# A change to a kernel

A Trainium2 kernel in raw Bass. Each change is traced through the code before it is run; then its result is given, and at the end why.

## The inputs

From the reference program:

~~~python
kernel_name = 'mk_cond_resid_d4_seqx_r8_019a22'
~~~

The reference program's inputs, by name, type and shape:

~~~text
x: float32 [32, 32, 512]
itok_B_0_15: int32 [32]
itok_Bx16_0_63: int32 [32, 16]
itok_B_207_1644: int32 [32]
itok_B_0_30: int32 [32]
itok_B_0_7: int32 [32]
L0_cond_weight: float32 [16, 512, 512]
L1_cond_Wq: float32 [4096, 512]
L1_cond_Wk: float32 [1024, 512]
L1_cond_Wv: float32 [1024, 512]
L1_cond_Wo: float32 [512, 4096]
L1_cond_q_norm_w: float32 [128]
L1_cond_k_norm_w: float32 [128]
L1_cond_k_cache: float32 [64, 32, 8, 128]
L1_cond_v_cache: float32 [64, 32, 8, 128]
L2_cond_weights: float32 [32, 32, 32]
L3_cond_W: float32 [512, 512]
L3_cond_Wr: float32 [8, 512]
L3_cond_A: float32 [8, 16, 512]
L3_cond_B: float32 [8, 512, 16]
~~~

## The kernel

This version passes the check below. Parts that the changes do not touch are left out, as marked.

~~~python
from contextlib import ExitStack
import numpy as np
import concourse.bass as bass
from concourse import mybir
F32 = mybir.dt.float32
F32R = mybir.dt.float32r
I32 = mybir.dt.int32
U32 = mybir.dt.uint32
ALU = mybir.AluOpType
ACT = mybir.ActivationFunctionType
AX_X = mybir.AxisListType.X
SP_ENGINE = mybir.EngineType.SP
P = 128
NB, SEQ, HID = 32, 32, 512
D, HQ, HK = 128, 32, 8
G = HQ // HK
PAGES, PSIZE, NPP = 64, 32, 16
L = NPP * PSIZE
KEYS = L + SEQ
NCH = L // P + 1
TB = P // SEQ
NT = NB // TB
KC = HID // P
QKV_BLOCKS = (HQ + 2 * HK) * D // HID
QK_BLOCKS = (HQ + HK) * D // HID
Q_BLOCKS = HQ * D // HID
QK_ROW = QK_BLOCKS * P
Q_COLS = Q_BLOCKS * P
SLOTS = NPP + 1
E, R = 8, 16
ER = E * R
SCALE = 1.0 / float(np.sqrt(D))
EPS = 1e-6
LANG_BIAS = 5.0
SCALING = 2.0
MASKED = -1e30
C_IDENT, C_FREQ, C_KEY, C_EXPERT, C_TOKEN = 0, P, P + D // 2, P + D // 2 + L, P + D // 2 + L + E
C_ALL = C_TOKEN + 1
TURN_A = 6.28125
TURN_B = float(np.round((2 * np.pi - TURN_A) * 2.0**21) / 2.0**21)
TURN_C = float(np.float32(2 * np.pi - TURN_A - TURN_B))
ROUND = 1.5 * 2.0**23
SIN_LIMIT = 3.1415925
def after_start(value):
    return not isinstance(value, int) or value > 0
def build(nc, x_tok, x_feat, adapter, pages, lens, subject, language, w0, wqkv, wo, kcache, vcache,
          q_w, k_w, w2, w3, a3, b3, consts, out):
    qk_dram = nc.dram_tensor("qk_scratch", (NB, D, QK_ROW), F32).ap()
    v_dram = nc.dram_tensor("v_scratch", (NB * SEQ, HK * D), F32).ap()
    o_dram = nc.dram_tensor("o_scratch", (NB, D, HQ * SEQ), F32).ap()
    x1_dram = nc.dram_tensor("x1_scratch", (NB * SEQ, HID), F32).ap()
    ctx = ExitStack()
    stage_a, stage_b, stage_c = ExitStack(), ExitStack(), ExitStack()
    with ctx:
        def sem(name):
            return ctx.enter_context(nc.semaphore(name))
        def keep(name, shape, dt=F32):
            return ctx.enter_context(nc.sbuf_tensor(name, shape, dt))
# ... lines 59 to 66 left out
        pages_all = keep("pages_all", [P, NB * NPP], I32)
# ... lines 68 to 72 left out
        def sa(name, shape, dt=F32):
            return stage_a.enter_context(nc.sbuf_tensor(name, shape, dt))
        def pa(name):
            return stage_a.enter_context(nc.psum_tensor(name, [P, HID], F32))
# ... lines 77 to 79 left out
        x1 = sa("x1", [P, 2, HID])
        w_raw = sa("w_raw", [P, 2, KC * HID])
# ... lines 82 to 84 left out
        staged = sa("staged", [P, 2, HID])
# ... lines 86 to 103 left out
        x1t_ps, _ = pa("x1t_ps"), pa("unused_ps")
        proj_ps = [pa(f"proj_ps{i}") for i in range(2)]
        stage_a.close()
        def sb(name, shape, dt=F32):
            return stage_b.enter_context(nc.sbuf_tensor(name, shape, dt))
        kt = sb("kt", [P, 2, SLOTS, HK * PSIZE])
        vt = sb("vt", [P, 2, NCH, HK * D])
        q_raw = sb("q_raw", [P, 2, Q_COLS])
# ... lines 112 to 122 left out
        s_ps = stage_b.enter_context(nc.psum_tensor("s_ps", [P, 2 * HID], F32))
        pt_ps = [stage_b.enter_context(nc.psum_tensor(f"pt_ps{i}", [P, 2 * HID], F32)) for i in range(2)]
        o_ps = [stage_b.enter_context(nc.psum_tensor(f"o_ps{i}", [P, HID], F32)) for i in range(2)]
        stage_b.close()
        SPLIT = (SLOTS + 1) // 2 * PSIZE
        scores_ps = s_ps[:, HID - SPLIT:HID - SPLIT + KEYS]
        def sc(name, shape, dt=F32):
            return stage_c.enter_context(nc.sbuf_tensor(name, shape, dt))
# ... lines 131 to 153 left out
        acc = [stage_c.enter_context(nc.psum_tensor(f"acc{i}", [P, HID], F32)) for i in range(NT)]
        stage_c.close()
        def gated_ps(t):
            return acc[NT - 2 + t // 4][:, t % 4 * P:(t % 4 + 1) * P]
        s_const = sem("s_const")
        s_l0in = [sem(f"s_l0in{i}") for i in range(2)]
        s_x1out = sem("s_x1out")
        s_wraw = [sem(f"s_wraw{i}") for i in range(2)]
        s_stored = [sem(f"s_stored{i}") for i in range(2)]
        s_vstored = [sem(f"s_vstored{i}") for i in range(2)]
        s_index = sem("s_index")
        s_table = sem("s_table")
        s_angle = sem("s_angle")
        s_trig = sem("s_trig")
        s_l0 = sem("s_l0")
        s_x1 = sem("s_x1")
        s_x1turn = sem("s_x1turn")
        s_x1hi = sem("s_x1hi")
        s_x1lo = sem("s_x1lo")
        s_whi = sem("s_whi")
        s_wlo = sem("s_wlo")
        s_proj = sem("s_proj")
        s_square = sem("s_square")
        s_cross = sem("s_cross")
# ... lines 178 to 182 left out
        s_staged = sem("s_staged")
        s_blank = sem("s_blank")
        s_q = [sem(f"s_q{i}") for i in range(2)]
        s_k = [sem(f"s_k{i}") for i in range(2)]
# ... lines 187 to 225 left out
        N_CONST = 8
        QK_UNITS, UNITS = QK_BLOCKS * NT, QKV_BLOCKS * NT
        BODY = 2 * NT
        PAIRS, TP = NB * HK, TB * HK
        K_DMAS = NPP + 1
        Q_SPLITS = (3, 4)
        HEADS = 2 * G
        def last_sequence(t, n):
            return isinstance(t, int) and TB * t + n // HK + 1 >= NB
        block = ctx.enter_context(nc.Block())
        @block.sync
        def _(sp):
# ... lines 238 to 240 left out
            sp.dma_start(lens_all[:, :], lens.partition_broadcast(P)).then_inc(s_const, 16)
            sp.dma_start(pages_all[:, :], pages.partition_broadcast(P)).then_inc(s_const, 16)
            sp.dma_start(lang_all[:, :], language.partition_broadcast(P)).then_inc(s_const, 16)
            sp.dma_start(qk_w[:, 0, :], q_w.partition_broadcast(P)).then_inc(s_const, 16)
            sp.dma_start(qk_w[:, 1, :], k_w.partition_broadcast(P)).then_inc(s_const, 16)
            sp.wait_ge(s_const, 16 * N_CONST)
            for t in range(NT):
                c = t % 2
                if t >= 2:
                    sp.wait_ge(s_l0, t - 1)
                    sp.wait_ge(s_x1, t - 1)
                sp.dma_start(x0t[:, c], x_feat[:, :, t * P:(t + 1) * P]).then_inc(s_l0in[c], 16)
                sp.dma_start(x0[:, c], x_tok[t * P:(t + 1) * P, :]).then_inc(s_l0in[c], 16)
                for b in range(TB):
                    a = sp.value_load(adapter_sb[0:1, TB * t + b:TB * t + b + 1], min_val=0,
                                      max_val=w0.shape[0] - 1)
                    sp.dma_start(w0_sb[:, c, b], w0[bass.ds(a, 1)].rearrange("o p c n -> (o p) c n"))\
                      .then_inc(s_l0in[c], 16)
                if t < 2:
                    sp.dma_start(w_raw[:, t], wqkv[t]).then_inc(s_wraw[t], 16)
                if t >= 1:
                    sp.wait_ge(s_x1, t)
                    sp.dma_start(x1_dram[(t - 1) * P:t * P, :], x1[:, (t - 1) % 2]).then_inc(s_x1out, 16)
            sp.wait_ge(s_x1, NT)
            sp.dma_start(x1_dram[(NT - 1) * P:NT * P, :], x1[:, (NT - 1) % 2]).then_inc(s_x1out, 16)
            def load_w(j, c):
                sp.wait_ge(s_wlo, j - 1)
                sp.dma_start(w_raw[:, c:c + 1], wqkv[bass.ds(j, 1)].rearrange("o p n -> p o n"))\
                  .then_inc(s_wraw[c], 16)
            def load_new(b, c):
                qk = qk_dram[bass.ds(b, 1)].rearrange("o d n -> (o d) n")
                sp.dma_start(q_raw[:, c], qk[:, 0:Q_COLS]).then_inc(s_q[c], 16)
                sp.dma_start(kt[:, c, NPP], qk[:, Q_COLS:]).then_inc(s_k[c], 16)
            def load_pages(b, c, with_new=False):
                _, page = nc.values_load_multi_w_load_instructions(
                    pages_all[0:1, bass.ds(b * NPP, NPP)], engines=[SP_ENGINE], min_val=0,
                    max_val=PAGES - 1)
                if with_new:
                    load_new(b, c)
                for j in range(NPP):
                    sp.dma_start(kt[:, c, j], kcache[bass.ds(page[j], 1)].rearrange("o d n -> (o d) n"))\
                      .then_inc(s_k[c], 16)
            load_w(2, 0)
            sp.wait_ge(s_l0, NT)
            load_pages(0, 0)
            load_pages(1, 1)
            def units(i):
                for n in range(BODY):
                    t, c = n % NT, n % 2
                    sp.wait_ge(s_staged, BODY * i + n + 1)
                    dst = qk_dram[TB * t:TB * t + TB, :, bass.ds((2 * i + n // NT) * P, P)]
                    sp.dma_start(dst.rearrange("b d n -> d b n"),
                                 staged[:, c].rearrange("d (b n) -> d b n", b=TB))\
                      .then_inc(s_stored[c], 16)
                    if n == 1:
                        load_w(2 * i + 3, 1)
                    if n == NT + 1 and not (isinstance(i, int) and 2 * i + 4 >= QKV_BLOCKS):
                        load_w(2 * i + 4, 0)
            with sp.Fori(0, QK_BLOCKS // 2 - 1) as i:
                units(i)
            units(QK_BLOCKS // 2 - 1)
            def load_new_v(b, c):
                sp.dma_start(vt[0:SEQ, c, NCH - 1], v_dram[bass.ds(b * SEQ, SEQ), :]).then_inc(s_vnew[c], 16)
            for u in range(QK_UNITS, UNITS):
                t, h, c = u % NT, u // NT - QK_BLOCKS, u % 2
                sp.wait_ge(s_square, u + 1)
                sp.dma_start(v_dram[t * P:(t + 1) * P, h * HID:(h + 1) * HID], square[:, c])\
                  .then_inc(s_vstored[c], 16)
                if u == QK_UNITS + 4:
                    for c in range(2):
                        sp.wait_ge(s_stored[c], 16 * QK_UNITS // 2)
                    sp.wait_ge(s_wlo, QKV_BLOCKS)
                    load_new(0, 0)
                    load_new(1, 1)
            for c in range(2):
                sp.wait_ge(s_vstored[c], 16 * (UNITS - QK_UNITS) // 2)
            load_new_v(0, 0)
            load_new_v(1, 1)
            def store_o(b, c):
                sp.wait_ge(s_o, HK * (b + 1))
                sp.dma_start(o_dram[bass.ds(b, 1)].rearrange("o d n -> (o d) n"),
                             o_sb[:, c].rearrange("d k n -> d (k n)")).then_inc(s_ostored[c], 16)
            def tile(t):
                for m in range(TB):
                    b, c = TB * t + m, m % 2
                    if isinstance(t, int) and b < 2:
                        continue
                    sp.wait_ge(s_klo, HK * (b - 1))
                    load_pages(b, c, with_new=True)
                    store_o(b - 2, c)
                    sp.wait_ge(s_pv, HK * (b - 1))
                    load_new_v(b, c)
# ... lines 333 to 335 left out
            def load_wo(k, c):
                sp.dma_start(wo_raw[c][:, :, :], wo[:, bass.ds(k * G, G), :]).then_inc(s_oin[c], 16)
            def load_heads(k, c):
                sp.dma_start(o_raw[c][:, :, :], o_dram[:, :, bass.ds(k * P, P)].rearrange("b d n -> d b n"))\
                  .then_inc(s_oin[c], 16)
# ... lines 341 to 343 left out
            load_wo(0, 0)
            for half in range(2):
                ks = slice(half * HK // 2, (half + 1) * HK // 2)
                sp.wait_ge(s_o, HK * (NB - 1) + ks.stop)
                sp.dma_start(o_dram[NB - 1, :, ks.start * P:ks.stop * P],
                             o_sb[:, 1, ks].rearrange("d k n -> d (k n)")).then_inc(s_ostored[1], 16)
                if half == 0:
                    sp.wait_ge(s_ostored[0], 16 * NB // 2)
                    sp.wait_ge(s_ostored[1], 16 * NB // 2)
                    load_heads(0, 0)
            sp.wait_ge(s_ostored[1], 16 * (NB // 2 + 1))
            load_wo(1, 1)
            load_heads(1, 1)
            sp.dma_start(w3_sb[:, :, :], w3).then_inc(s_late, 16)
            sp.dma_start(a3_sb[:, :, :], a3).then_inc(s_late, 16)
            sp.dma_start(b3_sb[:, :], b3).then_inc(s_late, 16)
            sp.wait_ge(s_x1out, 16 * NT)
            sp.dma_start(res1[:, :, :], x1_dram.rearrange("(t p) n -> p t n", p=P)).then_inc(s_late, 16)
            sp.wait_ge(s_w2blank, 1)
            for t in range(NT):
                _, subj = nc.values_load_multi_w_load_instructions(
                    subject_sb[0:1, t * TB:(t + 1) * TB], engines=[SP_ENGINE], min_val=0,
                    max_val=w2.shape[0] - 1)
                for b in range(TB):
                    q = slice(SEQ * b, SEQ * b + SEQ)
                    sp.dma_start(w2_sb[q, t, q], w2[bass.ds(subj[b], 1)].rearrange("o c d -> (o c) d"))\
                      .then_inc(s_late2, 16)
            with sp.Fori(1, HK // 2) as i:
                for c in range(2):
                    sp.wait_ge(s_olo, HEADS * (i - 1) + G * (c + 1))
# ... lines 374 to 380 left out
        def _(pool):
            pool.memset(minus_half[:, :], -0.5)
            def rows_of(b):
                pool.tensor_copy(v_now[:, :], v_rows[:, bass.ds(b * (NCH - 1), NCH - 1)])
                pool.drain()
            def gather(c, j):
                pool.indirect_dma_start(vt[:, c, j], None, vcache,
                                        bass.IndirectOffsetOnAxis(ap=v_now[:, j:j + 1], axis=0))\
                    .then_inc(s_v[c], 16)
            def units(i):
                for n in range(BODY):
                    u, c, r = BODY * i + n, n % 2, n % 4
                    pool.wait_ge(s_cross, u + 1)
                    pool.wait_ge(s_sumsq, u + 1)
                    pool.tensor_tensor(straight[:, r], straight[:, r], crossed[:, c], ALU.add)\
                        .then_inc(s_rot, 1)
                    pool.tensor_scalar(meansq[:, r], sumsq[:, r], 1.0 / D, EPS, ALU.mult, ALU.add)
                    pool.drain()
                    pool.tensor_tensor(rstd[:, r], meansq[:, r], minus_half[:, :], ALU.pow)\
                        .then_inc(s_rstd, 1)
            pool.wait_ge(s_index, 1)
            pool.wait_ge(s_x1lo, NT)
            pool.wait_ge(s_x1out, 16 * NT)
            for c in range(2):
                if c == 1:
                    pool.wait_ge(s_v[0], 16 * (NCH - 1))
                rows_of(c)
                for j in range(NCH - 1):
                    gather(c, j)
            with pool.Fori(0, QK_BLOCKS // 2) as i:
                units(i)
            def tile(t):
                for n in range(TP):
                    p, r = TP * t + n, n % 4
                    m = n // HK + 1
                    j = n % HK - (HK - NCH + 1)
                    fetch = not (isinstance(t, int) and TB * t + m in (1, NB))
                    if fetch and j == -1:
                        pool.wait_ge(s_v[(m + 1) % 2], 16 * (NCH - 1) * (2 * t + (m + 1) // 2))
                    if fetch and j == 0:
                        pool.wait_ge(s_pv, HK * (TB * t + m - 1))
                    pool.wait_ge(s_inv, p + 1)
                    pool.tensor_tensor(probs[:, r, 0:KEYS], probs[:, r, 0:KEYS],
                                       inverse[:, r:r + 1].to_broadcast([P, KEYS]), ALU.mult)\
                        .then_inc(s_norm, 1)
                    if fetch and j == -1:
                        rows_of(TB * t + m)
                    if fetch and j >= 0:
                        gather(m % 2, j)
            tile(0)
            with pool.Fori(1, NT - 1) as t:
                tile(t)
            tile(NT - 1)
        @block.scalar
        def _(act):
            act.wait_ge(s_angle, 1)
            act.activation(straight[:, 0], reduced[0], ACT.Sin).then_inc(s_trig, 1)
            act.activation(straight[:, 1], reduced[1], ACT.Sin).then_inc(s_trig, 1)
            act.activation(straight[:, 2], reduced[1], ACT.Sin, scale=-1.0).then_inc(s_trig, 1)
            def split_w(j, c, landed):
                act.wait_ge(s_wraw[c], 16 * landed)
                if after_start(NT * (j - 1)):
                    act.wait_ge(s_proj, NT * (j - 1))
                act.activation(w_hi[:, c], w_raw[:, c], ACT.Copy).then_inc(s_whi, 1)
            for t in range(NT):
                act.wait_ge(s_x1turn, t + 1)
                act.activation(x1t_hi[:, :, t * P:(t + 1) * P],
                               x1t_ps[:, :].rearrange("p (c n) -> p c n", c=KC), ACT.Copy)\
                   .then_inc(s_x1hi, 1)
                if t == 0:
                    split_w(0, 0, 1)
            def scale(u, n):
                act.wait_ge(s_rstd, u + 1)
                if after_start(u - 1):
                    act.wait_ge(s_turned, u - 1)
                for g in range(G):
                    last = act.activation(rotated[:, n % 2, g * D:(g + 1) * D],
                                          straight[:, n % 4, g * D:(g + 1) * D], ACT.Copy,
                                          scale=rstd[:, n % 4, g:g + 1])
                last.then_inc(s_scaled, 1)
            def stage(u, n, rounds):
                if after_start(rounds):
                    act.wait_ge(s_stored[n % 2], 16 * rounds)
                act.wait_ge(s_turned, u + 1)
                act.activation(staged[:, n % 2].rearrange("d (b g s) -> d g b s", b=TB, g=G),
                               turn_ps[n % 2][:, :].rearrange("d (g b s) -> d g b s", b=TB, g=G),
                               ACT.Copy).then_inc(s_staged, 1)
            def units(i):
                first, last = isinstance(i, int) and i == 0, isinstance(i, int) and i == QK_BLOCKS // 2
                for n in range(BODY):
                    u = BODY * i + n
                    if n == 2:
                        split_w(2 * i + 1, 1, i + 1)
                    if n == NT + 2 and not last:
                        split_w(2 * i + 2, 0, i + 2)
                    if last and n < 4:
                        if n < 2:
                            scale(u - 2, n - 2)
                        for m in ((n,), (n,), (2, 3), ())[n]:
                            stage(BODY * i + m - 4, m - 4, NT * i + (m - 4) // 2)
                    act.wait_ge(s_proj, u + 1)
                    if last:
                        if n >= 2:
                            act.wait_ge(s_vstored[n % 2], 16 * (n // 2))
                        else:
                            act.wait_ge(s_sumsq, u - 1)
                        act.activation(square[:, n % 2], proj_ps[n % 2][:, :], ACT.Copy)\
                           .then_inc(s_square, 1)
                    else:
                        if after_start(u - 1):
                            act.wait_ge(s_sumsq, u - 1)
                        act.activation(square[:, n % 2], proj_ps[n % 2][:, :], ACT.Square)\
                           .then_inc(s_square, 1)
                    if not (first and n < 2) and not last:
                        scale(u - 2, n - 2)
                    if not (first and n < 4) and not last:
                        stage(u - 4, n - 4, NT * i + (n - 4) // 2)
# ... lines 498 to 501 left out
            def split_k(t, n):
                hk, c, r = n % HK, n // HK % 2, n % 4
                p = TP * t + n
                if hk == 0:
                    act.wait_ge(s_k[c], 16 * K_DMAS * (2 * t + n // HK // 2 + 1))
                if after_start(p - 3):
                    act.wait_ge(s_scores, p - 3)
                act.activation(k_hi[:, r].rearrange("d (a b) -> d a b", b=PSIZE),
                               kt[:, c, :, hk * PSIZE:(hk + 1) * PSIZE], ACT.Copy).then_inc(s_khi, 1)
            def split_q(t, m, h):
                c, cols = m % 2, slice(h * Q_COLS // 2, (h + 1) * Q_COLS // 2)
                if h == 0:
                    act.wait_ge(s_q[c], 16 * (2 * t + m // 2 + 1))
                    if after_start(TB * t + m - 1):
                        act.wait_ge(s_scores, HK * (TB * t + m - 1))
                act.activation(q_hi[:, c, cols], q_raw[:, c, cols], ACT.Copy).then_inc(s_qhi, 1)
            def slot(t, n, do_exp, do_split):
                p = TP * t + n
                if not (isinstance(p, int) and p < 2):
                    act.wait_ge(s_pt, p - 1)
                    if after_start(p - 3):
                        act.wait_ge(s_pv, p - 3)
                    act.activation(probs_t[:, n % 2], pt_ps[n % 2][:, 0:NCH * P], ACT.Copy)\
                       .then_inc(s_ptc, 1)
                if do_split:
                    split_k(t, n + 2)
                if n % HK in Q_SPLITS and not last_sequence(t, n):
                    split_q(t, n // HK + 1, n % HK - Q_SPLITS[0])
                if do_exp:
                    act.wait_ge(s_low, p + 1)
                    act.activation(probs[:, n % 4, 0:KEYS], probs[:, n % 4, 0:KEYS], ACT.Exp,
                                   bias=low[:, n % 4:n % 4 + 1], scale=-1.0,
                                   accum_out=total[:, n % 4:n % 4 + 1]).then_inc(s_exp, 1)
# ... lines 535 to 538 left out
            for c in range(2):
                act.wait_ge(s_vstored[c], 16 * (UNITS - QK_UNITS) // 2)
            for n in range(TP):
                slot(0, n, True, True)
# ... lines 543 to 547 left out
            def head(i, n):
                c, g, h = n // G, n % G, HEADS * i + n
                if g == 0:
                    act.wait_ge(s_oin[c], 32 * (i + 1))
                if after_start(h - 1):
                    act.wait_ge(s_wo, h - 1)
                act.activation(o_hi[:, n % 2].rearrange("d (b s) -> d b s", s=SEQ),
                               o_raw[c][:, :, g * SEQ:(g + 1) * SEQ], ACT.Copy)
                act.activation(wo_hi[:, n % 2], wo_raw[c][:, g], ACT.Copy).then_inc(s_ohi, 1)
# ... lines 557 to 568 left out
        def _(pe):
            pe.wait_ge(s_const, 16 * N_CONST)
            def turn_x1(t):
                pe.wait_ge(s_x1, t + 1)
                if t >= 1:
                    pe.wait_ge(s_x1lo, t)
                for k in range(KC):
                    last = pe.transpose(x1t_ps[:, k * P:(k + 1) * P], x1[:, t % 2, k * P:(k + 1) * P],
                                        ident)
                last.then_inc(s_x1turn, 1)
            for t in range(NT):
                c = t % 2
                pe.wait_ge(s_l0in[c], 16 * (TB + 2) * (t // 2 + 1))
                if t >= 2:
                    pe.wait_ge(s_x1, t - 1)
                for k in range(KC):
                    for b in range(TB):
                        last = pe.matmul(l0_ps[c][SEQ * b:SEQ * b + SEQ, :],
                                         x0t[:, c, k, SEQ * b:SEQ * b + SEQ], w0_sb[:, c, b, k, :],
                                         start=(k == 0), stop=(k == KC - 1))
                last.then_inc(s_l0, 1)
                if t >= 1:
                    turn_x1(t - 1)
            turn_x1(NT - 1)
            pe.wait_ge(s_x1lo, NT)
            def project(u, n):
                t, c = n % NT, n // NT
                for k in range(KC):
                    xs, ws = slice(t * P, (t + 1) * P), slice(k * HID, (k + 1) * HID)
                    for a, w in ((x1t_hi, w_hi), (x1t_hi, w_lo), (x1t_lo, w_hi)):
                        last = pe.matmul(proj_ps[n % 2][:, :], a[:, k, xs], w[:, c, ws],
                                         start=(k == 0 and w is w_hi and a is x1t_hi),
                                         stop=(k == KC - 1 and a is x1t_lo))
                last.then_inc(s_proj, 1)
            def turn(u, n):
                pe.wait_ge(s_scaled, u + 1)
                if after_start(u - 1):
                    pe.wait_ge(s_staged, u - 1)
                for g in range(G):
                    last = pe.transpose(turn_ps[n % 2][:, g * P:(g + 1) * P],
                                        rotated[:, n % 2, g * D:(g + 1) * D], ident)
                last.then_inc(s_turned, 1)
            def units(i):
                first, last = isinstance(i, int) and i == 0, isinstance(i, int) and i == QK_BLOCKS // 2
                for n in range(BODY):
                    u = BODY * i + n
                    if n % NT == 0:
                        pe.wait_ge(s_wlo, 2 * i + n // NT + 1)
                    if after_start(u - 1):
                        if last and n >= 2:
                            pe.wait_ge(s_square, u - 1)
                        else:
                            pe.wait_ge(s_cross, u - 1)
                    project(u, n)
                    if not (first and n < 3) and not (last and n >= 3):
                        turn(u - 3, n - 3)
            units(0)
            with pe.Fori(1, QK_BLOCKS // 2) as i:
                units(i)
            units(QK_BLOCKS // 2)
            def scores(t, n):
                p, hk, c, r = TP * t + n, n % HK, n // HK % 2, n % 4
                if hk == 0:
                    pe.wait_ge(s_qlo, 2 * (TB * t + n // HK + 1))
                pe.wait_ge(s_klo, p + 1)
                if after_start(p):
                    pe.wait_ge(s_low, p)
                for lo, hi in ((0, SPLIT), (SPLIT, KEYS)):
                    for q, k in ((q_hi, k_hi), (q_hi, k_lo), (q_lo, k_hi)):
                        last = pe.matmul(scores_ps[:, lo:hi], q[:, c, hk * P:(hk + 1) * P],
                                         k[:, r, lo:hi], start=(q is q_hi and k is k_hi),
                                         stop=(q is q_lo))
                last.then_inc(s_scores, 1)
            def turn_probs(p, n):
                pe.wait_ge(s_norm, p + 1)
                if after_start(p - 1):
                    pe.wait_ge(s_ptc, p - 1)
                for j in range(NCH):
                    last = pe.transpose(pt_ps[n % 2][:, j * P:(j + 1) * P],
                                        probs[:, n % 4, j * P:(j + 1) * P], ident)
                last.then_inc(s_pt, 1)
# ... lines 650 to 662 left out
            def slot(t, n, do_scores, do_turn, do_values):
                p = TP * t + n
                if do_scores:
                    scores(t, n)
                if do_turn:
                    turn_probs(p - 2, n - 2)
                if do_values:
                    values(p - 3, (n - 3) % TP, 2 * t + (n - 3) // (2 * HK) + 1)
# ... lines 671 to 676 left out
            for n in range(3):
                slot(NT, n, False, n < 2, True)
            def head(i, n, first, last_head):
                pe.wait_ge(s_olo, HEADS * i + n + 1)
                for t in range(NT):
                    for a, w in ((o_hi, wo_hi), (o_hi, wo_lo), (o_lo, wo_hi)):
                        last = pe.matmul(acc[t][:, :], a[:, n % 2, t * P:(t + 1) * P], w[:, n % 2],
                                         start=(first and a is o_hi and w is wo_hi),
                                         stop=(last_head and a is o_lo))
                    if last_head:
                        last.then_inc(s_acc, 1)
                if not last_head:
                    last.then_inc(s_wo, 1)
# ... lines 690 to 714 left out
            def base(t):
                for k in range(KC):
                    pe.matmul(acc[t][:, :], r3t[:, t, k], w3_sb[:, k], start=(k == 0), stop=False)
# ... lines 718 to 732 left out
        def _(dve):
# ... lines 734 to 769 left out
            H = D // 2
            for w in range(2):
                for half in range(2):
                    here, other = (qk_w[:, w, x * H:(x + 1) * H].unsqueeze(1).to_broadcast([P, NT, H])
                                   for x in (half, 1 - half))
                    cosine, sine = (straight[:, x].rearrange("p (t f) -> p t f", f=H)
                                    for x in (0, 1 if half else 2))
                    dve.tensor_tensor(table[:, 2 * w, :, half * H:(half + 1) * H], cosine, here, ALU.mult)
                    last = dve.tensor_tensor(table[:, 2 * w + 1, :, half * H:(half + 1) * H], sine, other,
                                             ALU.mult)
            last.then_inc(s_table, 1)
            dve.wait_ge(s_table, 1)
            def split_w(j, c):
                dve.wait_ge(s_whi, j + 1)
                dve.tensor_tensor(w_lo[:, c], w_raw[:, c], w_hi[:, c].bitcast(F32), ALU.subtract)\
                   .then_inc(s_wlo, 1)
            for t in range(NT):
                c = t % 2
                dve.wait_ge(s_l0, t + 1)
                if t >= 2:
                    dve.wait_ge(s_x1out, 16 * (t - 1))
                    dve.wait_ge(s_x1turn, t - 1)
                dve.tensor_tensor(x1[:, c], l0_ps[c][:, :], x0[:, c], ALU.add).then_inc(s_x1, 1)
                dve.wait_ge(s_x1hi, t + 1)
                xs = slice(t * P, (t + 1) * P)
                dve.tensor_tensor(x1t_lo[:, :, xs], x1t_ps[:, :].rearrange("p (c n) -> p c n", c=KC),
                                  x1t_hi[:, :, xs].bitcast(F32), ALU.subtract).then_inc(s_x1lo, 1)
                if t == 0:
                    split_w(0, 0)
            def units(i, w):
                for n in range(BODY):
                    u, t = BODY * i + n, n % NT
                    if n == 4:
                        split_w(2 * i + 1, 1)
                    if n == NT + 4:
                        split_w(2 * i + 2, 0)
                    both = proj_ps[n % 2][:, :].rearrange("p (g h f) -> p g h f", g=G, h=2)
                    dve.wait_ge(s_square, u + 1)
                    if after_start(u - 3):
                        dve.wait_ge(s_scaled, u - 3)
                    dve.tensor_tensor(straight[:, n % 4].rearrange("p (g d) -> p g d", g=G),
                                      proj_ps[n % 2][:, :].rearrange("p (g d) -> p g d", g=G),
                                      table[:, 2 * w, t:t + 1, :].to_broadcast([P, G, D]), ALU.mult)
                    if after_start(u - 1):
                        dve.wait_ge(s_rot, u - 1)
                    swapped = crossed[:, n % 2].rearrange("p (g h f) -> p g h f", g=G, h=2)
                    for half in range(2):
                        last = dve.tensor_tensor(
                            swapped[:, :, half, :], both[:, :, 1 - half, :],
                            table[:, 2 * w + 1, t:t + 1, half * H:(half + 1) * H].to_broadcast([P, G, H]),
                            ALU.mult)
                    last.then_inc(s_cross, 1)
                    dve.tensor_reduce(sumsq[:, n % 4], square[:, n % 2].rearrange("p (g d) -> p g d", g=G),
                                      AX_X, ALU.add).then_inc(s_sumsq, 1)
            units(0, 0)
            with dve.Fori(1, Q_BLOCKS // 2) as i:
                units(i, 0)
            units(Q_BLOCKS // 2, 1)
            dve.wait_ge(s_proj, QK_UNITS + 4)
            split_w(QKV_BLOCKS - 1, 1)
            for c in range(2):
                dve.wait_ge(s_stored[c], 16 * QK_UNITS // 2)
                dve.wait_ge(s_vstored[c], 16 * (UNITS - QK_UNITS) // 2)
            dve.wait_ge(s_x1out, 16 * NT)
            dve.memset(vt[SEQ:2 * SEQ, :, NCH - 1], 0.0)
            dve.memset(vt[2 * SEQ:P, :, NCH - 1], 0.0)
            dve.memset(probs[:, :, KEYS:], 0.0)
            dve.memset(mask[:, :, L:], 0.0)
            dve.drain()
            dve.memset(low[:, :], 0.0).then_inc(s_blank, 1)
            dve.drain()
            def write_mask(b, c):
                dve.tensor_scalar(mask[:, c, 0:L], key_no, lens_f[:, bass.ds(b, 1)], MASKED, ALU.is_ge,
                                  ALU.mult)
                dve.drain()
            def split_k(t, n):
                hk, c, r = n % HK, n // HK % 2, n % 4
                dve.wait_ge(s_khi, TP * t + n + 1)
                dve.tensor_tensor(k_lo[:, r].rearrange("d (a b) -> d a b", b=PSIZE),
                                  kt[:, c, :, hk * PSIZE:(hk + 1) * PSIZE],
                                  k_hi[:, r].bitcast(F32).rearrange("d (a b) -> d a b", b=PSIZE),
                                  ALU.subtract).then_inc(s_klo, 1)
            def split_q(t, m, h):
                c, cols = m % 2, slice(h * Q_COLS // 2, (h + 1) * Q_COLS // 2)
                dve.wait_ge(s_qhi, 2 * (TB * t + m) + h + 1)
                dve.tensor_tensor(q_lo[:, c, cols], q_raw[:, c, cols], q_hi[:, c, cols].bitcast(F32),
                                  ALU.subtract).then_inc(s_qlo, 1)
            def slot(t, n, do_pair, do_inverse, do_split, do_o):
                p = TP * t + n
                if do_inverse:
                    dve.wait_ge(s_exp, p)
                if do_pair:
                    dve.wait_ge(s_scores, p + 1)
                if do_inverse:
                    dve.reciprocal(inverse[:, (n - 1) % 4:(n - 1) % 4 + 1],
                                   total[:, (n - 1) % 4:(n - 1) % 4 + 1]).then_inc(s_inv, 1)
                if do_pair:
                    dve.tensor_tensor_reduce(probs[:, n % 4, 0:KEYS], scores_ps, mask[:, n // HK % 2],
                                             -SCALE, 3e38, ALU.add, ALU.min, low[:, n % 4:n % 4 + 1])\
                       .then_inc(s_low, 1)
                if do_split:
                    split_k(t, n + 2)
                if n % HK in Q_SPLITS and not last_sequence(t, n):
                    split_q(t, n // HK + 1, n % HK - Q_SPLITS[0])
                if n % HK == Q_SPLITS[1] + 1 and not last_sequence(t, n):
                    write_mask(TB * t + n // HK + 1, (n // HK + 1) % 2)
                if do_o:
                    k = (n - 3) % TP
                    b, hk = k // HK, k % HK
                    done = 2 * t + (n - 3) // (2 * HK)
                    dve.wait_ge(s_pv, p - 2)
                    if hk == 0 and after_start(done):
                        dve.wait_ge(s_ostored[b % 2], 16 * done)
                    dve.tensor_copy(o_sb[:, b % 2, hk], o_ps[(n - 3) % 2][:, 0:P]).then_inc(s_o, 1)
            write_mask(0, 0)
            for h in range(2):
                split_q(0, 0, h)
            split_k(0, 0)
            split_k(0, 1)
            for n in range(TP):
                slot(0, n, True, n >= 1, True, n >= 3)
            with dve.Fori(1, NT - 1) as t:
                for n in range(TP):
                    slot(t, n, True, True, True, True)
            for n in range(TP + 3):
                slot(NT - 1, n, n < TP, n < TP + 1, n < TP - 2, True)
            dve.memset(w2_sb[:, :], 0.0).then_inc(s_w2blank, 1)
            def head(i, n):
                c, g, h = n // G, n % G, HEADS * i + n
                dve.wait_ge(s_ohi, h + 1)
                dve.tensor_tensor(o_lo[:, n % 2].rearrange("d (b s) -> d b s", s=SEQ),
                                  o_raw[c][:, :, g * SEQ:(g + 1) * SEQ],
                                  o_hi[:, n % 2].bitcast(F32).rearrange("d (b s) -> d b s", s=SEQ),
                                  ALU.subtract)
                dve.tensor_tensor(wo_lo[:, n % 2], wo_raw[c][:, g], wo_hi[:, n % 2].bitcast(F32),
                                  ALU.subtract).then_inc(s_olo, 1)
# ... lines 906 to 961 left out
def kernel(**inputs):
    import concourse.bacc as bacc
    from concourse.bass_utils import run_bass_kernel_spmd
    def arr(name):
        return np.asarray(inputs[name])
    def feature_chunks(w):
        return w.T.reshape(KC, P, -1).transpose(1, 0, 2)
# ... lines 969 to 1001 left out
    aps = {k: nc.dram_tensor(k, v.shape, mybir.dt.from_np(v.dtype), kind="ExternalInput").ap()
           for k, v in arrays.items()}
    out = nc.dram_tensor("out", (NB * SEQ, HID), F32, kind="ExternalOutput").ap()
# ... lines 1005 to 1008 left out
~~~

## The check

Each version is built for the chip and then run in the instruction-level simulator with its race detector on. The run must end, and the outputs must be finite and agree with the reference within bounds. A version can fail by a data race, a semaphore race, a deadlock, NaN or inf, wrong values, a read of memory that it has not written, or a refusal by the build. The simulator fills memory that was never written with NaN and refuses most reads of bytes that still belong to an earlier tile. The race detector takes semaphore waits and drains, with what follows from them, as order. Queue order serves between TensorE's matmuls and transposes, except in the row-tile case below; on another engine it does not order a compute instruction's write after an earlier compute instruction's read, whatever the distance. It also counts as data races, when nothing orders them, two engines on one PSUM bank and 32-partition quadrant, reads included; two matmuls from different row tiles of one tiling mode into one bank and quadrant; and two Pool instructions in which different Q7 cores both read or both write the same 16 partitions, the cores being counted from each operand's start partition. A wait on an engine's compute instruction covers its earlier compute instructions. Most reads of SBUF or PSUM bytes last written under another tensor's name are refused, padding included.

## Change 1, to the kernel above

~~~diff
--- before.py
+++ after.py
@@ -43,6 +43,8 @@
 SIN_LIMIT = 3.1415925
 def after_start(value):
     return not isinstance(value, int) or value > 0
+def place(i, n):
+    return (n // 2, n % 2) if isinstance(i, int) and i == 0 else (n % NT, n // NT)
 def build(nc, x_tok, x_feat, adapter, pages, lens, subject, language, w0, wqkv, wo, kcache, vcache,
           q_w, k_w, w2, w3, a3, b3, consts, out):
     qk_dram = nc.dram_tensor("qk_scratch", (NB, D, QK_ROW), F32).ap()
@@ -157,7 +159,7 @@
             return acc[NT - 2 + t // 4][:, t % 4 * P:(t % 4 + 1) * P]
         s_const = sem("s_const")
         s_l0in = [sem(f"s_l0in{i}") for i in range(2)]
-        s_x1out = sem("s_x1out")
+        s_x1out = [sem(f"s_x1out{i}") for i in range(2)]
         s_wraw = [sem(f"s_wraw{i}") for i in range(2)]
         s_stored = [sem(f"s_stored{i}") for i in range(2)]
         s_vstored = [sem(f"s_vstored{i}") for i in range(2)]
@@ -244,8 +246,36 @@
             sp.dma_start(qk_w[:, 0, :], q_w.partition_broadcast(P)).then_inc(s_const, 16)
             sp.dma_start(qk_w[:, 1, :], k_w.partition_broadcast(P)).then_inc(s_const, 16)
             sp.wait_ge(s_const, 16 * N_CONST)
+            def load_w(j, c):
+                if not isinstance(j, int) or j >= 2:
+                    sp.wait_ge(s_wlo, j - 1)
+                sp.dma_start(w_raw[:, c:c + 1], wqkv[bass.ds(j, 1)].rearrange("o p n -> p o n"))\
+                  .then_inc(s_wraw[c], 16)
+            def load_pages(b, c, with_new=False):
+                _, page = nc.values_load_multi_w_load_instructions(
+                    pages_all[0:1, bass.ds(b * NPP, NPP)], engines=[SP_ENGINE], min_val=0,
+                    max_val=PAGES - 1)
+                if with_new:
+                    load_new(b, c)
+                for j in range(NPP):
+                    sp.dma_start(kt[:, c, j], kcache[bass.ds(page[j], 1)].rearrange("o d n -> (o d) n"))\
+                      .then_inc(s_k[c], 16)
+            def load_new(b, c):
+                qk = qk_dram[bass.ds(b, 1)].rearrange("o d n -> (o d) n")
+                sp.dma_start(q_raw[:, c], qk[:, 0:Q_COLS]).then_inc(s_q[c], 16)
+                sp.dma_start(kt[:, c, NPP], qk[:, Q_COLS:]).then_inc(s_k[c], 16)
+            def store(i, n):
+                (t, half), c = place(i, n), n % 2
+                sp.wait_ge(s_staged, BODY * i + n + 1)
+                dst = qk_dram[TB * t:TB * t + TB, :, bass.ds((2 * i + half) * P, P)]
+                sp.dma_start(dst.rearrange("b d n -> d b n"),
+                             staged[:, c].rearrange("d (b n) -> d b n", b=TB))\
+                  .then_inc(s_stored[c], 16)
+            LAG = 10
             for t in range(NT):
                 c = t % 2
+                for n in range(max(2 * t - LAG, 0), max(2 * t + 2 - LAG, 0)):
+                    store(0, n)
                 if t >= 2:
                     sp.wait_ge(s_l0, t - 1)
                     sp.wait_ge(s_x1, t - 1)
@@ -256,49 +286,34 @@
                                       max_val=w0.shape[0] - 1)
                     sp.dma_start(w0_sb[:, c, b], w0[bass.ds(a, 1)].rearrange("o p c n -> (o p) c n"))\
                       .then_inc(s_l0in[c], 16)
-                if t < 2:
-                    sp.dma_start(w_raw[:, t], wqkv[t]).then_inc(s_wraw[t], 16)
+                if t == 0:
+                    load_w(0, 0)
+                    load_w(1, 1)
                 if t >= 1:
                     sp.wait_ge(s_x1, t)
-                    sp.dma_start(x1_dram[(t - 1) * P:t * P, :], x1[:, (t - 1) % 2]).then_inc(s_x1out, 16)
+                    sp.dma_start(x1_dram[(t - 1) * P:t * P, :], x1[:, (t - 1) % 2])\
+                      .then_inc(s_x1out[(t - 1) % 2], 16)
+            load_w(2, 0)
+            load_w(3, 1)
+            for n in range(2 * NT - LAG, 2 * NT + 2 - LAG):
+                store(0, n)
             sp.wait_ge(s_x1, NT)
-            sp.dma_start(x1_dram[(NT - 1) * P:NT * P, :], x1[:, (NT - 1) % 2]).then_inc(s_x1out, 16)
-            def load_w(j, c):
-                sp.wait_ge(s_wlo, j - 1)
-                sp.dma_start(w_raw[:, c:c + 1], wqkv[bass.ds(j, 1)].rearrange("o p n -> p o n"))\
-                  .then_inc(s_wraw[c], 16)
-            def load_new(b, c):
-                qk = qk_dram[bass.ds(b, 1)].rearrange("o d n -> (o d) n")
-                sp.dma_start(q_raw[:, c], qk[:, 0:Q_COLS]).then_inc(s_q[c], 16)
-                sp.dma_start(kt[:, c, NPP], qk[:, Q_COLS:]).then_inc(s_k[c], 16)
-            def load_pages(b, c, with_new=False):
-                _, page = nc.values_load_multi_w_load_instructions(
-                    pages_all[0:1, bass.ds(b * NPP, NPP)], engines=[SP_ENGINE], min_val=0,
-                    max_val=PAGES - 1)
-                if with_new:
-                    load_new(b, c)
-                for j in range(NPP):
-                    sp.dma_start(kt[:, c, j], kcache[bass.ds(page[j], 1)].rearrange("o d n -> (o d) n"))\
-                      .then_inc(s_k[c], 16)
-            load_w(2, 0)
-            sp.wait_ge(s_l0, NT)
-            load_pages(0, 0)
-            load_pages(1, 1)
+            sp.dma_start(x1_dram[(NT - 1) * P:NT * P, :], x1[:, (NT - 1) % 2])\
+              .then_inc(s_x1out[(NT - 1) % 2], 16)
+            for n in range(2 * NT + 2 - LAG, 2 * NT):
+                store(0, n)
             def units(i):
                 for n in range(BODY):
-                    t, c = n % NT, n % 2
-                    sp.wait_ge(s_staged, BODY * i + n + 1)
-                    dst = qk_dram[TB * t:TB * t + TB, :, bass.ds((2 * i + n // NT) * P, P)]
-                    sp.dma_start(dst.rearrange("b d n -> d b n"),
-                                 staged[:, c].rearrange("d (b n) -> d b n", b=TB))\
-                      .then_inc(s_stored[c], 16)
+                    store(i, n)
                     if n == 1:
+                        load_w(2 * i + 2, 0)
+                    if n == NT + 1:
                         load_w(2 * i + 3, 1)
-                    if n == NT + 1 and not (isinstance(i, int) and 2 * i + 4 >= QKV_BLOCKS):
-                        load_w(2 * i + 4, 0)
-            with sp.Fori(0, QK_BLOCKS // 2 - 1) as i:
+                    if isinstance(i, int) and n in (2, NT + 2):
+                        load_pages(n // NT, n // NT)
+            units(1)
+            with sp.Fori(2, QK_BLOCKS // 2) as i:
                 units(i)
-            units(QK_BLOCKS // 2 - 1)
             def load_new_v(b, c):
                 sp.dma_start(vt[0:SEQ, c, NCH - 1], v_dram[bass.ds(b * SEQ, SEQ), :]).then_inc(s_vnew[c], 16)
             for u in range(QK_UNITS, UNITS):
@@ -357,7 +372,8 @@
             sp.dma_start(w3_sb[:, :, :], w3).then_inc(s_late, 16)
             sp.dma_start(a3_sb[:, :, :], a3).then_inc(s_late, 16)
             sp.dma_start(b3_sb[:, :], b3).then_inc(s_late, 16)
-            sp.wait_ge(s_x1out, 16 * NT)
+            for c in range(2):
+                sp.wait_ge(s_x1out[c], 16 * NT // 2)
             sp.dma_start(res1[:, :, :], x1_dram.rearrange("(t p) n -> p t n", p=P)).then_inc(s_late, 16)
             sp.wait_ge(s_w2blank, 1)
             for t in range(NT):
@@ -398,16 +414,19 @@
                     pool.drain()
                     pool.tensor_tensor(rstd[:, r], meansq[:, r], minus_half[:, :], ALU.pow)\
                         .then_inc(s_rstd, 1)
+            units(0)
             pool.wait_ge(s_index, 1)
             pool.wait_ge(s_x1lo, NT)
-            pool.wait_ge(s_x1out, 16 * NT)
+            for c in range(2):
+                pool.wait_ge(s_x1out[c], 16 * NT // 2)
             for c in range(2):
                 if c == 1:
                     pool.wait_ge(s_v[0], 16 * (NCH - 1))
                 rows_of(c)
                 for j in range(NCH - 1):
                     gather(c, j)
-            with pool.Fori(0, QK_BLOCKS // 2) as i:
+                units(c + 1)
+            with pool.Fori(3, QK_BLOCKS // 2) as i:
                 units(i)
             def tile(t):
                 for n in range(TP):
@@ -439,16 +458,14 @@
             act.activation(straight[:, 2], reduced[1], ACT.Sin, scale=-1.0).then_inc(s_trig, 1)
             def split_w(j, c, landed):
                 act.wait_ge(s_wraw[c], 16 * landed)
-                if after_start(NT * (j - 1)):
-                    act.wait_ge(s_proj, NT * (j - 1))
+                if not isinstance(j, int) or j >= 2:
+                    act.wait_ge(s_proj, 2 * NT - 1 if isinstance(j, int) and j == 2 else NT * (j - 1))
                 act.activation(w_hi[:, c], w_raw[:, c], ACT.Copy).then_inc(s_whi, 1)
-            for t in range(NT):
+            def high_part(t):
                 act.wait_ge(s_x1turn, t + 1)
                 act.activation(x1t_hi[:, :, t * P:(t + 1) * P],
                                x1t_ps[:, :].rearrange("p (c n) -> p c n", c=KC), ACT.Copy)\
                    .then_inc(s_x1hi, 1)
-                if t == 0:
-                    split_w(0, 0, 1)
             def scale(u, n):
                 act.wait_ge(s_rstd, u + 1)
                 if after_start(u - 1):
@@ -469,9 +486,13 @@
                 first, last = isinstance(i, int) and i == 0, isinstance(i, int) and i == QK_BLOCKS // 2
                 for n in range(BODY):
                     u = BODY * i + n
-                    if n == 2:
+                    if first and n == 0:
+                        split_w(0, 0, 1)
+                    if first and n % 2 == 0:
+                        high_part(n // 2)
+                    if n == 0 if first else n == 2:
                         split_w(2 * i + 1, 1, i + 1)
-                    if n == NT + 2 and not last:
+                    if (n == BODY - 1 if first else n == NT + 2) and not last:
                         split_w(2 * i + 2, 0, i + 2)
                     if last and n < 4:
                         if n < 2:
@@ -576,7 +597,7 @@
                     last = pe.transpose(x1t_ps[:, k * P:(k + 1) * P], x1[:, t % 2, k * P:(k + 1) * P],
                                         ident)
                 last.then_inc(s_x1turn, 1)
-            for t in range(NT):
+            def layer_0(t):
                 c = t % 2
                 pe.wait_ge(s_l0in[c], 16 * (TB + 2) * (t // 2 + 1))
                 if t >= 2:
@@ -587,12 +608,9 @@
                                          x0t[:, c, k, SEQ * b:SEQ * b + SEQ], w0_sb[:, c, b, k, :],
                                          start=(k == 0), stop=(k == KC - 1))
                 last.then_inc(s_l0, 1)
-                if t >= 1:
-                    turn_x1(t - 1)
-            turn_x1(NT - 1)
-            pe.wait_ge(s_x1lo, NT)
-            def project(u, n):
-                t, c = n % NT, n // NT
+                turn_x1(t)
+            def project(i, n):
+                t, c = place(i, n)
                 for k in range(KC):
                     xs, ws = slice(t * P, (t + 1) * P), slice(k * HID, (k + 1) * HID)
                     for a, w in ((x1t_hi, w_hi), (x1t_hi, w_lo), (x1t_lo, w_hi)):
@@ -612,14 +630,17 @@
                 first, last = isinstance(i, int) and i == 0, isinstance(i, int) and i == QK_BLOCKS // 2
                 for n in range(BODY):
                     u = BODY * i + n
-                    if n % NT == 0:
-                        pe.wait_ge(s_wlo, 2 * i + n // NT + 1)
+                    if first and n % 2 == 0:
+                        layer_0(n // 2)
+                        pe.wait_ge(s_x1lo, n // 2 + 1)
+                    if n < 2 if first else n % NT == 0:
+                        pe.wait_ge(s_wlo, 2 * i + place(i, n)[1] + 1)
                     if after_start(u - 1):
                         if last and n >= 2:
                             pe.wait_ge(s_square, u - 1)
                         else:
                             pe.wait_ge(s_cross, u - 1)
-                    project(u, n)
+                    project(i, n)
                     if not (first and n < 3) and not (last and n >= 3):
                         turn(u - 3, n - 3)
             units(0)
@@ -783,25 +804,28 @@
                 dve.wait_ge(s_whi, j + 1)
                 dve.tensor_tensor(w_lo[:, c], w_raw[:, c], w_hi[:, c].bitcast(F32), ALU.subtract)\
                    .then_inc(s_wlo, 1)
-            for t in range(NT):
+            def layer_0(t):
                 c = t % 2
                 dve.wait_ge(s_l0, t + 1)
                 if t >= 2:
-                    dve.wait_ge(s_x1out, 16 * (t - 1))
+                    dve.wait_ge(s_x1out[c], 16 * (t // 2))
                     dve.wait_ge(s_x1turn, t - 1)
                 dve.tensor_tensor(x1[:, c], l0_ps[c][:, :], x0[:, c], ALU.add).then_inc(s_x1, 1)
+                if t == 0:
+                    split_w(0, 0)
                 dve.wait_ge(s_x1hi, t + 1)
                 xs = slice(t * P, (t + 1) * P)
                 dve.tensor_tensor(x1t_lo[:, :, xs], x1t_ps[:, :].rearrange("p (c n) -> p c n", c=KC),
                                   x1t_hi[:, :, xs].bitcast(F32), ALU.subtract).then_inc(s_x1lo, 1)
-                if t == 0:
-                    split_w(0, 0)
             def units(i, w):
                 for n in range(BODY):
-                    u, t = BODY * i + n, n % NT
-                    if n == 4:
+                    first = isinstance(i, int) and i == 0
+                    u, t = BODY * i + n, place(i, n)[0]
+                    if first and n % 2 == 0:
+                        layer_0(n // 2)
+                    if n == 0 if first else n == 4:
                         split_w(2 * i + 1, 1)
-                    if n == NT + 4:
+                    if n == BODY - 1 if first else n == NT + 4:
                         split_w(2 * i + 2, 0)
                     both = proj_ps[n % 2][:, :].rearrange("p (g h f) -> p g h f", g=G, h=2)
                     dve.wait_ge(s_square, u + 1)
@@ -829,8 +853,8 @@
             split_w(QKV_BLOCKS - 1, 1)
             for c in range(2):
                 dve.wait_ge(s_stored[c], 16 * QK_UNITS // 2)
-                dve.wait_ge(s_vstored[c], 16 * (UNITS - QK_UNITS) // 2)
-            dve.wait_ge(s_x1out, 16 * NT)
+            for c in range(2):
+                dve.wait_ge(s_x1out[c], 16 * NT // 2)
             dve.memset(vt[SEQ:2 * SEQ, :, NCH - 1], 0.0)
             dve.memset(vt[2 * SEQ:P, :, NCH - 1], 0.0)
             dve.memset(probs[:, :, KEYS:], 0.0)
@@ -886,6 +910,8 @@
                 split_q(0, 0, h)
             split_k(0, 0)
             split_k(0, 1)
+            for c in range(2):
+                dve.wait_ge(s_vstored[c], 16 * (UNITS - QK_UNITS) // 2)
             for n in range(TP):
                 slot(0, n, True, n >= 1, True, n >= 3)
             with dve.Fori(1, NT - 1) as t:
~~~

### Trace

1. Hunks in order.
- `place(i, n)` is added: (n//2, n%2) for i = 0, else (n%NT, n//NT).
- `s_x1out` becomes two semaphores.
- Sync: `load_w`, `load_pages` and `load_new` move up. `store(0, n)` is woven into the layer-0 loop with LAG = 10. `load_w(2,0)` and `load_w(3,1)` follow that loop. The page loads go into `units(1)`, and Fori runs over 2..4.
- Pool: `units(0)` comes before the gathers, `units(1)` and `units(2)` come after each set, and Fori runs over 3..4.
- Scalar: `high_part`, and new places for `split_w`.
- Tensor: `layer_0(t)` is inside `units(0)`.
- Vector: `layer_0` is inside `units(0)`. The `s_vstored` wait moves from before the memsets to before the first slot.

Constants: NT 8, BODY 16, QK_BLOCKS 10, QKV_BLOCKS 12, QK_UNITS 80, UNITS 96.

2. Does every engine agree on the unit order? Project, the table index and the store all use `place`. At i = 0, n = 5 they give t = 2, block 1. Store writes columns `(2*i+half)*P` = 128..255 for sequences 8..11. At i = 1, n = 9 they give t = 1, block 3. At i = 5 `place` returns the old form. The mapping is consistent.

3. First trip, n = 0. Sync loads t = 0, then w_raw 0 and 1 with no wait. PE runs layer 0, `s_l0`=1. Vector writes x1, `s_x1`=1, then `split_w(0,0)` waits `s_whi` 1. Scalar has done `split_w(0,0,1)` before `high_part(0)`, so 1 arrives. PE transposes, `s_x1turn`=1. Scalar writes x1t_hi, then `split_w(1,1,1)`. Vector writes x1t_lo, then waits `s_whi` 2. PE waits `s_x1lo` 1 and `s_wlo` 1, and at n = 1 `s_wlo` 2. No cycle here.

4. Middle trips: can sync block on a store whose unit needs a later load? At t = 5 it waits `s_staged` 2, made by scalar at n = 5, which needs layer 2 only. At t = 6, staged 4 comes at n = 7 (layer 3). At t = 7, staged 6 comes at n = 9 (layer 4). After the loop, stores 6 and 7 need staged 8 at n = 11 (layer 5). All those loads were issued earlier. Vector's x1 guard at t = 5 needs `s_x1out[1]` 32, from x1 stores 1 and 3, issued by sync trip 4. At t = 7 it needs 48, and store 5 goes out in sync trip 6. These close.

5. End of `units(0)`. Sync waits `s_x1` 8. Vector reaches layer 7 after unit 13. Scalar at n = 13 runs `stage(9)` with rounds 4, needing stores 1, 3, 5, 7, all issued before that wait. At n = 12 it needs stores 0, 2, 4, 6, likewise. At n = 14 `high_part(7)` needs `s_x1` 8 through PE, then `stage(10)` needs store 8, which sync issues after `s_x1` 8 with `s_staged` 9 already made at n = 12. So no deadlock.

6. Weights. Scalar at n = 15 runs `split_w(2,0,2)`, waiting `s_wraw[0]` 32 and `s_proj` 15. Slot 0 is last read by unit 14, the fifteenth project. Vector's w_lo write follows `s_whi` 3, so it inherits that order. `split_w(3,1,2)` at u = 18 waits `s_proj` 16, and unit 15 was the last reader of slot 1. `split_w(4,0,3)` waits 24, and units 16..23 read slot 0. Raw loads: block 2 waits `s_wlo` 1, block 3 waits 2, block 4 waits 3, block 11 waits 10. Slot 1 gets 1, 3, 5, 7, 9, 11: six loads, matching landed = 6 at i = 5.

7. Can different increments meet one wait? The Trainium skill (DMA page) warns that two DMAs in flight sharing a semaphore fill each other's count. x1 store 2 is issued after `s_x1` 3, and vector waited `s_x1out[0]` 16 before that, so one per semaphore is in flight. Store 2 of staged waits staged 3, after `stage(2)` waited `s_stored[0]` 16. The second w_raw load follows `s_wlo`, after scalar's wraw wait. Each is sound.

8. PSUM reuse. l0_ps[c] at t ≥ 2 is guarded by `pe.wait_ge(s_x1, t - 1)`. x1t_ps is guarded by `pe.wait_ge(s_x1lo, t)`, with vector behind `s_x1hi`. proj_ps passes PE, scalar, vector through `s_proj`, `s_square`, `s_cross`. l0_ps and turn_ps are now live together; their declarations are left out. Two l0, two turn, two x1t/unused and two proj banks make exactly eight, which is consistent with separate banks.

9. x1t_hi and x1t_lo: scalar and vector write columns of t after PE has read columns of t-1. The `xs` slices are disjoint, and PE reads t only after `s_x1lo` t+1.

10. Pool. `units(0)` must not wait for all of layer 0, and it now precedes `s_x1lo` 8. The memset of minus_half reaches pow over `pool.drain()`. Gathers start after `s_x1lo` 8 and both `s_x1out` at 64, so x0, w0_sb and x1 are finished. `rows_of(1)` follows `s_v[0]` 64. Units run 0, 1, 2, then 3..4: five in all. This matches the 80 units.

11. Page loads in `units(1)`: sync has passed `s_x1` 8, and vector waited `s_l0` 8 before that. kt is as well guarded as by the removed `s_l0` wait. `load_new` still runs after `s_stored` and `s_wlo` 12.

12. Moved `s_vstored` wait. Do the memsets of vt, probs tails, mask tails and low, plus `write_mask(0,0)`, now hit live stage-A bytes? Before them stand `s_proj` 84, `s_whi` 12, both `s_stored` at 640, and `s_x1out`. Projections 84..95 and the V stores from square may be in flight, so w_hi, w_lo, x1t_hi, x1t_lo and square are live. staged, rotated, straight, crossed and table are finished, since all 80 turned units are stored. q_lo and k_lo come after `s_qhi`/`s_khi` from scalar. The probs body comes after the moved wait. Which stage-A bytes lie under mask, low and the probs tails is decided by left-out declarations. vt follows kt: 34816 + 40960 = 75776 bytes, plausibly ending in x1, which `s_x1out` covers. The printed lines show no overlap with square or the weights, but do not exclude one.

13. Other readers of `s_x1out`: residual load, pool and vector all wait for 16*8/2 = 64 on each half, four stores each. No old scalar-semaphore use remains in the printed lines.

14. Weighing. The handshakes of the fused phase close, values map consistently, and the semaphore splits are right. The riskiest new accesses are the early memsets of probs and mask; `s_stored` and `s_x1out` close them against the finished buffers, while the move of `s_vstored` leaves a possible race with square or the projection operands if the layout overlaps. The forecast is a pass, with a data race as the main alternative.

Verdict before the run: it passes the check (chance of passing: 66 in 100).

### Result

The version passed the check.

## Why change 1 passed

A near version deadlocked:

~~~text
DeadlockException: Deadlock detected!
simulate(): machine quiescent with 13 timeline(s) still parked — deadlock:
  Core 0: SP waits for DVE, DVE waits for ACT, ACT waits for SP.
  The program has branches, so an instruction said to be still to come may never run.
  Core 0: SP is stuck at I-570 (DMACopy, kernel.py:298): s_x1 (Sem115) is 7 and must be >= 8. DVE I-9332 (TensorTensor, kernel.py:809) would add 1, but comes 6 instructions after I-9323, where DVE is stuck.
[cut]
~~~

From that version to this one (the hunks that bear on the fault; 6 others are left out):

~~~diff
--- before.py
+++ after.py
@@ -292,16 +292,15 @@
                 if t >= 1:
                     sp.wait_ge(s_x1, t)
-                    sp.dma_start(x1_dram[(t - 1) * P:t * P, :], x1[:, (t - 1) % 2]).then_inc(s_x1out, 16)
+                    sp.dma_start(x1_dram[(t - 1) * P:t * P, :], x1[:, (t - 1) % 2])\
+                      .then_inc(s_x1out[(t - 1) % 2], 16)
             load_w(2, 0)
             load_w(3, 1)
+            for n in range(2 * NT - LAG, 2 * NT + 2 - LAG):
+                store(0, n)
             sp.wait_ge(s_x1, NT)
-            sp.dma_start(x1_dram[(NT - 1) * P:NT * P, :], x1[:, (NT - 1) % 2]).then_inc(s_x1out, 16)
-            for n in range(2 * NT - LAG, 2 * NT):
+            sp.dma_start(x1_dram[(NT - 1) * P:NT * P, :], x1[:, (NT - 1) % 2])\
+              .then_inc(s_x1out[(NT - 1) % 2], 16)
+            for n in range(2 * NT + 2 - LAG, 2 * NT):
                 store(0, n)
-                if n == 2 * NT - LAG:
-                    sp.wait_ge(s_l0, NT)
-                    load_pages(0, 0)
-                if n == 2 * NT - LAG + 2:
-                    load_pages(1, 1)
             def units(i):
                 for n in range(BODY):
~~~

The fused first phase could most easily break where Sync turns from feeding layer 0 to draining `staged`. Scalar handles `stage(8)` at n = 12. It has `rounds` = 4, so it waits for `s_stored[0]` at 64, which takes stores 0, 2, 4 and 6. Inside the layer-0 loop LAG = 10 issues only stores 0 to 5. Vector reaches `layer_0(7)` at n = 14, after unit 13, and unit 13 needs Scalar's square of that unit.

The near version put `sp.wait_ge(s_x1, NT)` ahead of store 6. Its message shows that ring: SP at `s_x1` 7, needing 8, waits for DVE, DVE for ACT, ACT for SP. The cut message does not name Scalar's wait; by count it is likely `stage(8)` on `s_stored[0]`.

This version runs `for n in range(2 * NT - LAG, 2 * NT + 2 - LAG)`, stores 6 and 7, before that wait. They need only `s_staged` 7 and 8, made at n = 10 and 11, with layers up to 5. Scalar then passes `stage(8)` and `stage(9)`, Vector reaches the last x1 tile, and Sync goes on to stores 8 to 15. The rule comes from the code: an in-order engine must not wait for an event that needs an instruction still behind that wait.

On a chip. No chip run of this version is shown, and a pass in the simulator leaves that open.

The trace in hindsight. The forecast was right. Steps 4 and 5 decided it: stores 6 and 7 need only layer 5, and `stage(8)` needs store 6 before Vector gets to layer 7. Step 8 rested on left-out declarations for the eight PSUM banks. Step 12 left open whether the early memsets overlap `square` or the projection operands; no printed line shows the layout, and the pass settles that the checker met no race there.

To carry over. When stores are woven behind loads on one in-order queue, count for each wait which stores lie behind it, and whether the engine that would satisfy the wait needs one of them first through a two-slot buffer.
